# Graph attention over edges with layer norms and a feed-forward block

A Trainium2 kernel in raw Bass, and a series of changes to it. Each change is traced through the code, then its result is given.

The kernel fills a table in HBM with one row per node, walks the edges in `C` tiles to fold an online softmax into that table, and then walks the nodes in `NC` chunks for the residual and the feed-forward part. In the edge phase Pool gathers rows and scatters results, VectorE computes statistics, scores and the fold, ScalarE runs `Relu`, `Copy` and `Exp`, and PE transposes and multiplies into PSUM. `pipeline` gives these engines the same sequence of steps, in which `at(lag)` names the tile that a stage handles; many buffers have two slots, chosen by `slot(2)`. The engines are ordered by semaphores that count up over all tiles, such as `front`, `mid` and `fold` with 4, 14 and 14 increments per tile. The node phase works in the same way, with loads and stores issued from the sync engine.

## The inputs

The reference program's inputs, by name, type and shape:

~~~text
x: float32 [100000, 256]
src: int32 [25000]
dst: int32 [25000]
edge_attr_16: float32 [25000, 16]
L0_gnn_W: float32 [256, 256]
L0_gnn_att_src: float32 [8, 32]
L0_gnn_att_dst: float32 [8, 32]
L0_gnn_bias: float32 [256]
L0_gnn_ln_g: float32 [256]
L0_gnn_ln_b: float32 [256]
L0_gnn_W1: float32 [256, 256]
L0_gnn_b1: float32 [256]
L0_gnn_W2: float32 [256, 256]
L0_gnn_b2: float32 [256]
~~~

## The kernel

This version passes the check below. Parts that the changes do not touch are left out, as marked.

~~~python
from contextlib import ExitStack
import concourse.bass as bass
from concourse import mybir
P = 128
F32 = mybir.dt.float32
F32R = mybir.dt.float32r
I32 = mybir.dt.int32
ALU = mybir.AluOpType
ACT = mybir.ActivationFunctionType
AX_X = mybir.AxisListType.X
EPS = 1e-5
SLOPE = 0.2
FAR = 1e30
class Place:
    def __init__(self, number, slot_of, live, looped):
        self.n = number
        self.slot_of = slot_of
        self.live = live
        self.looped = looped
    def slot(self, slots):
        return self.slot_of % slots
    def after(self, k):
        return self.looped or self.n >= k
def pipeline(eng, step, tiles, depth, unroll):
    first = -(-(depth + unroll) // unroll) * unroll
    last = (tiles - 1) // unroll * unroll
    def fixed(s):
        step(lambda lag: Place(s - lag, s - lag + 16 * unroll, 0 <= s - lag < tiles, False))
    for s in range(first):
        fixed(s)
    with eng.Fori(0, (last - first) // unroll) as turn:
        i = turn * unroll + first
        for u in range(unroll):
            step(lambda lag, u=u: Place(i + (u - lag), u - lag + 16 * unroll, True, True))
    for s in range(last, tiles + depth):
        fixed(s)
def gat_kernel(nc, x, src, dst, w, att_src, att_dst, bias, ln_g, ln_b, w1, b1, w2, b2, out):
    N, D = x.shape
    (E,) = src.shape
    H, HD = att_src.shape
    KC = D // P
    C = -(-E // P)
    FULL = E // C
    REST = E - FULL * C
    NR = D + 2 * H
    DH = D + H
    TR = 16
    NB = -(-(N + 2 * P) // (P * TR))
    NT = NB * P * TR
    NONE = N + P
    Q = 4
    CH = P * Q
    NC = -(-N // CH)
    assert KC == 2 and FULL == P - 1 and C % 2 == 0 and NC % 4 == 0 and NT >= NONE + P
    table = nc.dram_tensor("table", [NT, NR], F32, kind="Internal").ap()
    with ExitStack() as whole:
        def sem(name, stack=whole):
            return stack.enter_context(nc.semaphore(name))
        def sb(name, shape, dt=F32, stack=whole):
            return stack.enter_context(nc.sbuf_tensor(name, shape, dt))
        def ps(name, shape, stack):
            return stack.enter_context(nc.psum_tensor(name, shape, F32))
        passed = {nc.vector: sem("passed_vector"), nc.gpsimd: sem("passed_gpsimd")}
        def own_wait(eng):
            eng.sem_inc(passed[eng])
        ident = sb("ident", [P, P])
        below = sb("below", [P, P])
        half = sb("half", [P, 8])
        wd = sb("wd", [P, KC, DH])
        wa = sb("wa", [P, KC, H])
        bias_row = sb("bias_row", [1, DH])
# ... lines 72 to 76 left out
        b2b = sb("b2b", [P, D])
        x_index = sb("x_index", [P, C, 2], I32)
        d_index = sb("d_index", [P, C], I32)
        d_value = sb("d_value", [P, C, 2])
        with ExitStack() as st:
# ... lines 82 to 108 left out
            LOADS = 12
            @block.sync
            def _(sp):
                by_row = "(c p) n -> p c n"
                sp.dma_start(biasb[:], bias.rearrange("(a n) -> a n", a=1).broadcast_to([P, D])).then_inc(loaded, 16)
                sp.dma_start(wf[:], w.rearrange(by_row, p=P)).then_inc(loaded, 16)
                sp.dma_start(w1f[:], w1.rearrange(by_row, p=P)).then_inc(loaded, 16)
                sp.dma_start(w2f[:], w2.rearrange(by_row, p=P)).then_inc(loaded, 16)
                for k, a in enumerate((att_src, att_dst)):
                    sp.dma_start(att[:, k], a.rearrange("(a h) d -> a (h d)", a=1).broadcast_to([P, D])).then_inc(loaded, 16)
                sp.dma_start(b2b[:], b2.rearrange("(a n) -> a n", a=1).broadcast_to([P, D])).then_inc(loaded, 16)
                for col, v in ((gcol, ln_g), (lbcol, ln_b), (b1col, b1)):
                    for c in range(KC):
                        if col is not gcol or c >= 0:
                            sp.dma_start(col[:, c:c + 1], v[c * P:(c + 1) * P].rearrange("(p a) -> p a", a=1)).then_inc(loaded, 16)
                sp.wait_ge(padded, 2)
                for tile, v in ((s_in, src), (d_index, dst)):
                    sp.dma_start(tile[0:FULL, :], v[0:FULL * C].rearrange("(p t) -> p t", t=C)).then_inc(indexed, 16)
                    sp.dma_start(tile[FULL:P, 0:REST], v[FULL * C:E].rearrange("(p t) -> p t", p=1)).then_inc(indexed, 16)
                sp.wait_ge(fill_ready, 1)
                rows = table.rearrange("(b p r) n -> b p (r n)", p=P, r=TR)
                with sp.Fori(0, NB) as b:
                    sp.dma_start(rows[bass.ds(b, 1)].rearrange("a p n -> (a p) n"), fill[:].rearrange("p r n -> p (r n)")).then_inc(filled, 16)
                sp.wait_ge(filled, 16 * NB)
            @block.gpsimd
            def _(pool):
                pool.memset(s_in[:], 0).then_inc(padded, 1)
                pool.memset(d_index[:], NONE).then_inc(padded, 1)
                pool.memset(ident[:], 0.0)
                pool.memset(below[:], 1.0)
                pool.memset(half[:], -0.5)
                pool.memset(ones_row[:], 1.0)
                pool.iota(sparei[:], pattern=[[0, 1]], base=N, channel_multiplier=1).then_inc(made, 1)
                pool.wait_ge(made, 1)
                pool.affine_select(out=ident[:], in_=ident[:], compare_op=ALU.not_equal, fill=1.0, base=0,
                                   pattern=[[-1, P]], channel_multiplier=1)
                pool.affine_select(out=below[:], in_=below[:], compare_op=ALU.is_gt, fill=0.0, base=0,
                                   pattern=[[-1, P]], channel_multiplier=1).then_inc(made, 1)
            @block.vector
            def _(dve):
                dve.wait_ge(loaded, 16 * 13)
                nc.vector.tensor_copy(fill[:, :, 0:D], biasb[:].rearrange("p (a n) -> p a n", a=1).broadcast_to([P, TR, D]))
                nc.vector.memset(fill[:, :, D:NR], 0.0).then_inc(fill_ready, 1)
                nc.vector.tensor_copy(bias_row[:, 0:D], biasb[0:1, :])
                nc.vector.memset(bias_row[:, D:DH], 0.0)
                for c in range(KC):
                    nc.vector.tensor_scalar(w1g[:, c], w1f[:, c], gcol[:, c:c + 1], None, ALU.mult)
                nc.vector.tensor_copy(wd[:, :, 0:D], wf[:])
                for c in range(KC):
                    for k in range(2):
                        ins = nc.vector.tensor_tensor(prod[:, c, k], wf[:, c], att[:, k], ALU.mult)
                ins.then_inc(folded, 1)
                dve.wait_ge(folded, 1)
                nc.vector.tensor_reduce(wad[:], prod[:].rearrange("p c k (h d) -> p c k h d", h=H), AX_X, ALU.add).then_inc(folded, 1)
                dve.wait_ge(made, 2)
                nc.vector.tensor_copy(wplus[:], wf[:])
                nc.vector.tensor_copy(spare[:], sparei[:]).then_inc(folded, 1)
                dve.wait_ge(folded, 3)
                nc.vector.tensor_copy(wd[:, :, D:DH], wad[:, :, 0])
                nc.vector.tensor_tensor(wa[:], wad[:, :, 0], wad[:, :, 1], ALU.add)
                for c in range(KC):
                    diagonal = wplus[:, c, c * P:(c + 1) * P]
                    ins = nc.vector.tensor_tensor(diagonal, diagonal, ident[:], ALU.add)
                ins.then_inc(folded, 1)
                dve.wait_ge(indexed, 64)
                nc.vector.tensor_copy(x_index[:, :, 0], s_in[:])
                nc.vector.tensor_scalar(x_index[:, :, 1], d_index[:], float(N - 1), None, ALU.min)
                nc.vector.tensor_copy(d_value[:, :, 0], d_index[:]).then_inc(folded, 1)
                dve.wait_ge(folded, 5)
                nc.vector.tensor_scalar(d_value[:, :, 1], d_value[:, :, 0], -1.0, spare[:, 0:1], ALU.mult, ALU.add)
                dve.wait_ge(split, 3)
                for parts, whole_w in ((wi, wplus), (w1p, w1g), (w2p, w2f)):
                    nc.vector.tensor_tensor(parts[1][:], whole_w[:], parts[0][:].bitcast(F32), ALU.subtract)
                dve.wait_ge(turned0, 1)
                nc.vector.tensor_tensor(b1e[:], pb[:, :, 0], b1col[:], ALU.add).then_inc(folded, 1)
            @block.scalar
            def _(act):
                act.wait_ge(folded, 4)
                for parts, whole_w in ((wi, wplus), (w1p, w1g), (w2p, w2f)):
                    nc.scalar.activation(parts[0][:], whole_w[:], ACT.Copy).then_inc(split, 1)
            @block.tensor
            def _(pe):
                pe.wait_ge(loaded, 16 * 13)
                for o in range(KC):
                    for c in range(KC):
                        ins = nc.tensor.matmul(pb[:, o, 0:1], w1f[:, c, o * P:(o + 1) * P], lbcol[:, c:c + 1],
                                               start=(c == 0), stop=(c == KC - 1))
                ins.then_inc(turned0, 1)
        with ExitStack() as st:
# ... lines 198 to 261 left out
            FRONT, MID, FOLD = 4, 14, 14
            DEPTH = 3
            @block.gpsimd
            def _(pool):
                def step(at):
                    a, m, b, c = at(0), at(1), at(2), at(3)
                    if c.live:
                        k = c.slot(2)
                        pool.wait_ge(mid, MID * (c.n + 1)) if False else None
                        if c.after(2):
                            pool.wait_ge(old_landed[k], 8 * (c.n - k))
                        pool.tensor_copy(gd[:, k], d_index[:, bass.ds(c.n, 1)]).then_inc(dst_ready, 1)
                        if c.after(1):
                            pool.wait_ge(stored, 16 * c.n)
                        pool.wait_ge(dst_ready, c.n + 1)
                        if c.after(2):
                            pool.wait_ge(fold, FOLD * (c.n - 1))
                        own_wait(pool)
                        pool.indirect_dma_start(old[:, k], None, table, bass.IndirectOffsetOnAxis(gd[:, k], 0)).then_inc(old_landed[k], 16)
                    if a.live:
                        k = a.slot(2)
                        if a.after(2):
                            pool.wait_ge(x_landed[k], 16 * (a.n - k))
                            pool.wait_ge(h_made, 2 * (a.n - 1))
                        pool.tensor_copy(gi[:, k], x_index[:, bass.ds(a.n, 1)].rearrange("p a b -> p (a b)")).then_inc(idx_ready, 1)
                        pool.wait_ge(idx_ready, a.n + 1)
                        own_wait(pool)
                        for j in range(2):
                            pool.indirect_dma_start(xg[:, k, j], None, x, bass.IndirectOffsetOnAxis(gi[:, k, j:j + 1], 0)).then_inc(x_landed[k], 16)
                    if m.live:
                        k = m.slot(2)
                        pool.wait_ge(front, FRONT * m.n + 2)
                        own_wait(pool)
                        pool.tensor_scalar(ve[:, k], mv[:, k, :, 1], EPS, None, ALU.add).then_inc(rooted, 1)
                        pool.wait_ge(rooted, 2 * m.n + 1)
                        pool.tensor_tensor(rstd[:, k], ve[:, k], half[:, 0:2], ALU.pow).then_inc(rooted, 1)
                        pool.wait_ge(h_made, 2 * (m.n + 1))
                        if m.after(2):
                            pool.wait_ge(h_turned, m.n - 1)
                        pool.tensor_tensor(hdif[:, k], hg[:, k, 0], hg[:, k, 1], ALU.subtract).then_inc(dif_made, 1)
                    if c.live:
                        k = c.slot(2)
                        pool.wait_ge(fold, FOLD * (c.n + 1))
                        own_wait(pool)
                        pool.indirect_dma_start(table, bass.IndirectOffsetOnAxis(si[:, k], 0), new[:, k], None).then_inc(stored, 16)
                pipeline(pool, step, C, DEPTH, 2)
                pool.wait_ge(stored, 16 * C)
            @block.scalar
            def _(act):
                def step(at):
                    m, b, c = at(1), at(2), at(3)
                    if b.live:
                        k = b.slot(2)
                        act.wait_ge(h_turned, b.n + 1)
                        if b.after(2):
                            act.wait_ge(produced, b.n - 1)
                        nc.scalar.activation(hT[:, k], pT[:], ACT.Copy).then_inc(hT_ready, 1)
                    if m.live:
                        k = m.slot(2)
                        act.wait_ge(front, FRONT * m.n + 4)
                        act.wait_ge(rooted, 2 * (m.n + 1))
                        if m.after(2):
                            act.wait_ge(dif_made, m.n - 1)
                            act.wait_ge(h_turned, m.n - 1)
                        for j in range(2):
                            nc.scalar.activation(hg[:, k, j], xg[:, k, j], ACT.Relu, bias=nmr[:, k, j:j + 1],
                                                 scale=rstd[:, k, j:j + 1]).then_inc(h_made, 1)
                    if b.live:
                        k = b.slot(2)
                        act.wait_ge(mid, MID * b.n + 12)
                        if b.after(1):
                            act.wait_ge(mid, MID * b.n)
                        if b.after(2):
                            act.wait_ge(summed, b.n - 1)
                        nc.scalar.activation(weighed[:, k, D:DH], shifted[:], ACT.Exp).then_inc(exped, 1)
                    if c.live:
                        act.wait_ge(fold, FOLD * c.n + 6)
                        nc.scalar.activation(fade[:], pair[:], ACT.Exp).then_inc(faded, 1)
                pipeline(act, step, C, DEPTH, 2)
            @block.tensor
            def _(pe):
                def step(at):
                    b = at(2)
                    if not b.live:
                        return
                    k = b.slot(2)
                    pe.wait_ge(dif_made, b.n + 1)
                    if b.after(1):
                        pe.wait_ge(hT_ready, b.n)
                    for j, h in enumerate((hdif[:, k], hg[:, k, 1])):
                        for c in range(KC):
                            ins = nc.tensor.transpose(pT[:, 2 * j + c], h[:, c * P:(c + 1) * P], ident[:])
                    ins.then_inc(h_turned, 1)
                    pe.wait_ge(row_asked, b.n + 1)
                    if b.after(1):
                        pe.wait_ge(mid, MID * b.n)
                    nc.tensor.transpose(pR[:, 0:P], dv[:, k, 0:1].broadcast_to([P, P]), ident[:]).then_inc(row_turned, 1)
                    pe.wait_ge(hT_ready, b.n + 1)
                    nc.tensor.matmul(pD[:, 0:DH], ones_row[:], bias_row[:], start=True, stop=False)
                    for c in range(KC):
                        nc.tensor.matmul(pD[:, 0:DH], hT[:, k, c], wd[:, c], start=False, stop=(c == KC - 1))
                    for c in range(KC):
                        ins = nc.tensor.matmul(pS[:, 0:H], hT[:, k, KC + c], wa[:, c], start=(c == 0), stop=(c == KC - 1))
                    ins.then_inc(produced, 1)
                    pe.wait_ge(mid, MID * b.n + 7)
                    for h in range(H):
                        ins = nc.tensor.transpose(pG[:, h], raw[:, 0, h:h + 1].broadcast_to([P, P]), ident[:])
                    ins.then_inc(spread_out, 1)
                    pe.wait_ge(mid, MID * (b.n + 1))
                    pe.wait_ge(exped, b.n + 1)
                    if b.after(2):
                        pe.wait_ge(fold, FOLD * (b.n - 1))
                    nc.tensor.matmul(pV[k][:, 0:DH], same[:, k], weighed[:, k], start=True, stop=True).then_inc(summed, 1)
                pipeline(pe, step, C, DEPTH, 2)
            @block.vector
            def _(dve):
                def step(at):
                    m, b, c = at(1), at(2), at(3)
                    if m.live:
                        k = m.slot(2)
                        dve.wait_ge(x_landed[k], 16 * (m.n - k) + 32)
                        if m.after(2):
                            dve.wait_ge(rooted, 2 * (m.n - 1))
                        for j in range(2):
                            ins = nc.vector.bn_stats(stats[:, k, j], xg[:, k, j])
                        ins.then_inc(front, 1)
                        dve.wait_ge(front, FRONT * m.n + 1)
                        own_wait(dve)
                        for j in range(2):
                            ins = nc.vector.bn_aggr(mv[:, k, j], stats[:, k, j])
                        ins.then_inc(front, 1)
                    if b.live:
                        k = b.slot(2)
                        M0 = MID * b.n
                        if b.after(2):
                            dve.wait_ge(summed, b.n - 1)
                        nc.vector.tensor_copy(dv[:, k], d_value[:, bass.ds(b.n, 1)].rearrange("p a b -> p (a b)")).then_inc(row_asked, 1)
                        dve.wait_ge(row_asked, b.n + 1)
                        dve.wait_ge(row_turned, b.n + 1)
                        nc.vector.tensor_scalar(same[:, k], pR[:, 0:P], dv[:, k, 0:1], None, ALU.is_equal).then_inc(mid, 1)
                        dve.wait_ge(mid, M0 + 1)
                        nc.vector.tensor_scalar(apart[:], same[:, k], 1.0, FAR, ALU.subtract, ALU.mult).then_inc(mid, 1)
                        nc.vector.tensor_tensor(lower[:], same[:, k], below[:], ALU.mult).then_inc(mid, 1)
                        dve.wait_ge(mid, M0 + 3)
                        nc.vector.tensor_reduce(dups[:], lower[:], AX_X, ALU.max).then_inc(mid, 1)
                        dve.wait_ge(mid, M0 + 4)
                        nc.vector.tensor_scalar(spare_if[:], dups[:], dv[:, k, 1:2], dv[:, k, 0:1], ALU.mult, ALU.add).then_inc(mid, 1)
                        dve.wait_ge(mid, M0 + 5)
                        if b.after(2):
                            dve.wait_ge(stored, 16 * (b.n - 1))
                        nc.vector.tensor_copy(si[:, k], spare_if[:]).then_inc(mid, 1)
                        dve.wait_ge(produced, b.n + 1)
                        nc.vector.tensor_copy(s_own[:, 0], pS[:, 0:H])
                        nc.vector.memset(raw[:, 1], 0.0)
                        nc.vector.tensor_copy(raw[:, 0], pD[:, D:DH]).then_inc(mid, 1)
                    if m.live:
                        k = m.slot(2)
                        dve.wait_ge(rooted, 2 * (m.n + 1))
                        if m.after(2):
                            dve.wait_ge(h_made, 2 * (m.n - 1))
                        nc.vector.scalar_tensor_tensor(nmr[:, k], mv[:, k, :, 0], -1.0, rstd[:, k], ALU.mult, ALU.mult).then_inc(front, 2)
                    if b.live:
                        k = b.slot(2)
                        dve.wait_ge(spread_out, b.n + 1)
                        nc.vector.tensor_tensor(spread[:], pG[:], apart[:].rearrange("p (a n) -> p a n", a=1).broadcast_to([P, H, P]), ALU.add).then_inc(mid, 1)
                        dve.wait_ge(mid, M0 + 8)
                        nc.vector.tensor_reduce(raw[:, 2], spread[:], AX_X, ALU.max).then_inc(mid, 1)
                        dve.wait_ge(mid, M0 + 9)
                        nc.vector.tensor_tensor(rawsum[:], raw[:], s_own[:].broadcast_to([P, 3, H]), ALU.add).then_inc(mid, 1)
                        dve.wait_ge(mid, M0 + 10)
                        nc.vector.scalar_tensor_tensor(score[:, k], rawsum[:], SLOPE, rawsum[:], ALU.mult, ALU.max).then_inc(mid, 1)
                        dve.wait_ge(mid, M0 + 11)
                        nc.vector.tensor_tensor(shifted[:], score[:, k, 0], score[:, k, 2], ALU.subtract).then_inc(mid, 1)
                        dve.wait_ge(exped, b.n + 1)
                        nc.vector.tensor_tensor(weighed[:, k, 0:D].rearrange("p (h d) -> p h d", h=H),
                                                pD[:, 0:D].rearrange("p (h d) -> p h d", h=H),
                                                weighed[:, k, D:DH].rearrange("p (h d) -> p h d", d=1).broadcast_to([P, H, HD]),
                                                ALU.mult).then_inc(mid, 2)
                    if c.live:
                        k = c.slot(2)
                        F0 = FOLD * c.n
                        lo, hi = old[:, k, D:DH], old[:, k, DH:NR]
                        dve.wait_ge(old_landed[k], 8 * (c.n - k) + 16)
                        if c.after(2):
                            dve.wait_ge(stored, 16 * (c.n - 1))
                        nc.vector.scalar_tensor_tensor(mine[:], hi, 0.0, score[:, k, 1], ALU.is_equal, ALU.mult).then_inc(fold, 1)
                        nc.vector.scalar_tensor_tensor(lold[:], hi, 0.0, hi, ALU.is_equal, ALU.add).then_inc(fold, 1)
                        dve.wait_ge(fold, F0 + 1)
                        nc.vector.tensor_tensor(pair[:, 0], mine[:], lo, ALU.add).then_inc(fold, 1)
                        dve.wait_ge(fold, F0 + 3)
                        nc.vector.tensor_tensor(new[:, k, D:DH], pair[:, 0], score[:, k, 2], ALU.max).then_inc(fold, 1)
                        dve.wait_ge(fold, F0 + 4)
                        nc.vector.tensor_tensor(pair[:, 0], pair[:, 0], new[:, k, D:DH], ALU.subtract).then_inc(fold, 1)
                        nc.vector.tensor_tensor(pair[:, 1], score[:, k, 2], new[:, k, D:DH], ALU.subtract).then_inc(fold, 1)
                        dve.wait_ge(faded, c.n + 1)
                        dve.wait_ge(summed, c.n + 1)
                        nc.vector.tensor_tensor(part[:, 0], lold[:], fade[:, 0], ALU.mult)
                        nc.vector.tensor_tensor(part[:, 1], pV[k][:, D:DH], fade[:, 1], ALU.mult).then_inc(fold, 1)
                        dve.wait_ge(fold, F0 + 7)
                        nc.vector.tensor_tensor(new[:, k, DH:NR], part[:, 0], part[:, 1], ALU.add).then_inc(fold, 1)
                        dve.wait_ge(fold, F0 + 8)
                        nc.vector.tensor_scalar(recip[:], new[:, k, DH:NR], 1e-16, None, ALU.add).then_inc(fold, 1)
                        dve.wait_ge(fold, F0 + 9)
                        nc.vector.reciprocal(recip[:], recip[:]).then_inc(fold, 1)
                        dve.wait_ge(fold, F0 + 10)
                        nc.vector.tensor_tensor(scale[:, 0], part[:, 0], recip[:], ALU.mult)
                        nc.vector.tensor_tensor(scale[:, 1], fade[:, 1], recip[:], ALU.mult).then_inc(fold, 1)
                        dve.wait_ge(fold, F0 + 11)
                        def per_head(ap):
                            return ap.rearrange("p (h d) -> p h d", h=H)
                        def widened(j):
                            return scale[:, j].rearrange("p (h d) -> p h d", d=1).broadcast_to([P, H, HD])
                        nc.vector.tensor_tensor(per_head(kept[:]), per_head(old[:, k, 0:D]), widened(0), ALU.mult)
                        nc.vector.tensor_tensor(per_head(added[:]), per_head(pV[k][:, 0:D]), widened(1), ALU.mult).then_inc(fold, 1)
                        dve.wait_ge(fold, F0 + 12)
                        nc.vector.tensor_tensor(new[:, k, 0:D], kept[:], added[:], ALU.add).then_inc(fold, 2)
                pipeline(dve, step, C, DEPTH, 2)
        with ExitStack() as st:
            xs = sb("xs", [P, 4, Q, D], F32, st)
            xb = sb("xb", [P, 4, Q, D], F32, st)
            msg = sb("msg", [P, 2, Q, D], F32, st)
            cen = sb("cen", [P, 2, Q, D], F32, st)
            cT = [sb(f"cT{k}", [P, 2, KC, CH], F32R, st) for k in range(2)]
            r = sb("r", [P, 2, Q, D], F32, st)
# ... lines 486 to 489 left out
            y = sb("y", [P, 2, Q, D], F32, st)
            sta = sb("sta", [P, 2, 2, Q, 6], F32, st)
            mvn = sb("mvn", [P, 2, 2, Q, 2], F32, st)
            ven = sb("ven", [P, 2, 2, Q], F32, st)
            rsn = sb("rsn", [P, 2, 2, Q], F32, st)
            nmn = sb("nmn", [P, 2, Q], F32, st)
            nm1 = sb("nm1", [P, 2, Q], F32, st)
            pt = ps("pt", [P, 2, 512], st)
            p1 = ps("p1", [P, 2, 512], st)
            p2 = ps("p2", [P, 2, 512], st)
            p3 = ps("p3", [P, 2, 512], st)
            xs_in = [sem(f"xs_in{k}", st) for k in range(4)]
            msg_in = [sem(f"msg_in{k}", st) for k in range(2)]
            y_out = [sem(f"y_out{k}", st) for k in range(2)]
            norm1 = sem("norm1", st)
            root1 = sem("root1", st)
            less1 = sem("less1", st)
            centred = sem("centred", st)
            xb_made = sem("xb_made", st)
            c_turned = sem("c_turned", st)
            cT_high = sem("cT_high", st)
            cT_low = sem("cT_low", st)
            times_w = sem("times_w", st)
# ... lines 513 to 528 left out
            DEPTH = 4
            LEAD = 3
            def rows(of, at, cols):
                if at.looped:
                    first = at.n * CH
                else:
                    first = min(at.n * CH, N - CH)
                return of[bass.ds(first, CH), 0:cols].rearrange("(p q) n -> p q n", q=Q)
            @block.sync
            def _(sp):
                def step(at):
                    a, o = at(0), at(DEPTH + LEAD)
                    if a.live:
                        k = a.slot(4)
                        if a.after(4):
                            sp.wait_ge(xb_made, a.n - 3)
                            sp.wait_ge(centred, a.n - 3)
                        sp.dma_start(xs[:, k], rows(x, a, D)).then_inc(xs_in[k], 16)
                    g = at(1)
                    if g.live:
                        j = g.slot(2)
                        if g.after(2):
                            sp.wait_ge(r_made, Q * (g.n - 1))
                        sp.dma_start(msg[:, j], rows(table, g, D)).then_inc(msg_in[j], 16)
                    if o.live:
                        j = o.slot(2)
                        sp.wait_ge(y_made, 2 * (o.n + 1))
                        if not o.looped and o.n == NC - 1:
                            sp.wait_ge(y_out[1 - j], 16 * ((o.n - 1) // 2 + 1))
                        sp.dma_start(rows(out, o, D), y[:, j]).then_inc(y_out[j], 16)
                pipeline(sp, step, NC, DEPTH + LEAD, 4)
                for j in range(2):
                    sp.wait_ge(y_out[j], 16 * (NC // 2))
            @block.vector
            def _(dve):
                def step(at):
                    f, a, b, o = at(0), at(1), at(3), at(5)
                    if f.live:
                        k, j = f.slot(4), f.slot(2)
                        dve.wait_ge(xs_in[k], 4 * (f.n - k) + 16)
                        if f.after(2):
                            dve.wait_ge(root1, ROOT * (f.n - 1))
                            dve.wait_ge(centred, f.n - 1)
                        for q in range(Q):
                            ins = nc.vector.bn_stats(sta[:, j, 0, q], xs[:, k, q])
                        ins.then_inc(norm1, 1)
                        dve.wait_ge(norm1, NORM1 * f.n + 1)
                        own_wait(dve)
                        for q in range(Q):
                            ins = nc.vector.bn_aggr(mvn[:, j, 0, q], sta[:, j, 0, q])
                        ins.then_inc(norm1, 1)
                    if a.live:
                        j = a.slot(2)
                        for c in range(KC):
                            dve.wait_ge(cT_high, 2 * a.n + c + 1)
                            if a.after(2) and c == 0:
                                dve.wait_ge(times_w, 2 * (a.n - 1))
                            nc.vector.tensor_tensor(cT[1][:, j, c], pt[:, c], cT[0][:, j, c].bitcast(F32), ALU.subtract).then_inc(cT_low, 1)
                    if o.live:
                        j, k = o.slot(2), o.slot(4)
                        dve.wait_ge(xb_made, o.n + 1)
                        if o.after(2):
                            dve.wait_ge(y_out[j], 8 * (o.n - j))
                        for c in range(2):
                            dve.wait_ge(times_w2, 2 * o.n + c + 1)
                            nc.vector.tensor_tensor(y[:, j, 2 * c:2 * c + 2], p3[:, c].rearrange("p (q n) -> p q n", q=2),
                                                    xb[:, k, 2 * c:2 * c + 2], ALU.add).then_inc(y_made, 1)
                    if b.live:
                        j = b.slot(2)
                        for c in range(KC):
                            dve.wait_ge(nT_high, 2 * b.n + c + 1)
                            if b.after(2) and c == 0:
                                dve.wait_ge(times_w1, 2 * (b.n - 1))
                            nc.vector.tensor_tensor(nT[1][:, j, c], pt[:, c], nT[0][:, j, c].bitcast(F32), ALU.subtract).then_inc(nT_low, 1)
                    if a.live:
                        j = a.slot(2)
                        dve.wait_ge(msg_in[j], 8 * (a.n - j) + 16)
                        if a.after(2):
                            dve.wait_ge(rn_made, a.n - 1)
                        for q in range(Q):
                            if q % 2 == 0:
                                dve.wait_ge(times_w, 2 * a.n + q // 2 + 1)
                            nc.vector.scalar_tensor_tensor(r[:, j, q], p1[:, q // 2, (q % 2) * D:(q % 2 + 1) * D],
                                                           rsn[:, j, 0, q:q + 1], msg[:, j, q], ALU.mult, ALU.add).then_inc(r_made, 1)
                        for q in range(Q):
                            dve.wait_ge(r_made, Q * a.n + q + 1)
                            ins = nc.vector.bn_stats(sta[:, j, 1, q], r[:, j, q])
                        ins.then_inc(norm2, 1)
                        dve.wait_ge(norm2, NORM2 * a.n + 1)
                        if a.after(2):
                            dve.wait_ge(root2, ROOT * (a.n - 1))
                        own_wait(dve)
                        for q in range(Q):
                            ins = nc.vector.bn_aggr(mvn[:, j, 1, q], sta[:, j, 1, q])
                        ins.then_inc(norm2, 1)
                pipeline(dve, step, NC, DEPTH + 1, 4)
            @block.gpsimd
            def _(pool):
                def step(at):
                    f, a, b, g, u = at(0), at(1), at(2), at(2), at(4)
                    if f.live:
                        k, j = f.slot(4), f.slot(2)
                        pool.wait_ge(norm1, NORM1 * (f.n + 1))
                        if f.after(2):
                            pool.wait_ge(r_made, Q * (f.n - 1))
                        own_wait(pool)
                        pool.tensor_scalar(ven[:, j, 0], mvn[:, j, 0, :, 1], EPS, None, ALU.add).then_inc(root1, 1)
                        pool.wait_ge(root1, ROOT * f.n + 1)
                        pool.tensor_tensor(rsn[:, j, 0], ven[:, j, 0], half[:, 0:Q], ALU.pow).then_inc(root1, 1)
                        if f.after(2):
                            pool.wait_ge(centred, f.n - 1)
                        own_wait(pool)
                        pool.tensor_scalar(nm1[:, j], mvn[:, j, 0, :, 0], -1.0, None, ALU.mult).then_inc(less1, 1)
                    if u.live:
                        j = u.slot(2)
                        for c in range(KC):
                            pool.wait_ge(uT_high, 2 * u.n + c + 1)
                            if u.after(2) and c == 0:
                                pool.wait_ge(times_w2, 2 * (u.n - 1))
                            pool.tensor_tensor(uT[1][:, j, c], up[:, j, c], uT[0][:, j, c].bitcast(F32), ALU.subtract).then_inc(uT_low, 1)
                    if g.live:
                        j = g.slot(2)
                        pool.wait_ge(norm2, NORM2 * (g.n + 1))
                        if g.after(2):
                            pool.wait_ge(rn_made, g.n - 1)
                        own_wait(pool)
                        pool.tensor_scalar(ven[:, j, 1], mvn[:, j, 1, :, 1], EPS, None, ALU.add).then_inc(root2, 1)
                        pool.wait_ge(root2, ROOT * g.n + 1)
                        pool.tensor_tensor(rsn[:, j, 1], ven[:, j, 1], half[:, 0:Q], ALU.pow).then_inc(root2, 1)
                        pool.wait_ge(root2, ROOT * g.n + 2)
                        pool.tensor_tensor(nmn[:, j], mvn[:, j, 1, :, 0], rsn[:, j, 1], ALU.mult).then_inc(shift2, 1)
                        pool.wait_ge(shift2, 2 * g.n + 1)
                        own_wait(pool)
                        pool.tensor_scalar(nmn[:, j], nmn[:, j], -1.0, None, ALU.mult).then_inc(shift2, 1)
                    if a.live:
                        k = a.slot(4)
                        if a.after(4):
                            pool.wait_ge(y_made, 2 * (a.n - 3))
                        pool.tensor_tensor(xb[:, k], xs[:, k], b2b[:].rearrange("p (a n) -> p a n", a=1).broadcast_to([P, Q, D]), ALU.add).then_inc(xb_made, 1)
                pipeline(pool, step, NC, DEPTH + 1, 4)
            @block.scalar
            def _(act):
                def step(at):
                    f, a, g, b = at(0), at(1), at(2), at(3)
                    if f.live:
                        k, j = f.slot(4), f.slot(2)
                        act.wait_ge(less1, f.n + 1)
                        if f.after(2):
                            act.wait_ge(c_turned, 2 * (f.n - 1))
                        for q in range(Q):
                            ins = nc.scalar.activation(cen[:, j, q], xs[:, k, q], ACT.Relu, bias=nm1[:, j, q:q + 1])
                        ins.then_inc(centred, 1)
                    if a.live:
                        j = a.slot(2)
                        for c in range(KC):
                            act.wait_ge(c_turned, 2 * a.n + c + 1)
                            if a.after(2) and c == 0:
                                act.wait_ge(times_w, 2 * (a.n - 1))
                                act.wait_ge(cT_low, 2 * (a.n - 1))
                            nc.scalar.activation(cT[0][:, j, c], pt[:, c], ACT.Copy).then_inc(cT_high, 1)
                    if b.live:
                        j = b.slot(2)
                        for c in range(KC):
                            act.wait_ge(n_turned, 2 * b.n + c + 1)
                            if b.after(2) and c == 0:
                                act.wait_ge(times_w1, 2 * (b.n - 1))
                                act.wait_ge(nT_low, 2 * (b.n - 1))
                            nc.scalar.activation(nT[0][:, j, c], pt[:, c], ACT.Copy).then_inc(nT_high, 1)
                    if g.live:
                        j = g.slot(2)
                        act.wait_ge(shift2, 2 * (g.n + 1))
                        if g.after(2):
                            act.wait_ge(n_turned, 2 * (g.n - 1))
                        for q in range(Q):
                            ins = nc.scalar.activation(rn[:, j, q], r[:, j, q], ACT.Identity, bias=nmn[:, j, q:q + 1], scale=rsn[:, j, 1, q:q + 1])
                        ins.then_inc(rn_made, 1)
                    if b.live:
                        j = b.slot(2)
                        if b.after(2):
                            act.wait_ge(uT_low, 2 * (b.n - 1))
                            act.wait_ge(times_w2, 2 * (b.n - 1))
                        for c in range(KC):
                            act.wait_ge(times_w1, 2 * b.n + c + 1)
                            nc.scalar.activation(up[:, j, c], p2[:, c], ACT.Relu, bias=b1e[:, c:c + 1]).then_inc(up_made, 1)
                        for c in range(KC):
                            act.wait_ge(up_made, 2 * b.n + c + 1)
                            nc.scalar.activation(uT[0][:, j, c], up[:, j, c], ACT.Copy).then_inc(uT_high, 1)
                pipeline(act, step, NC, DEPTH + 1, 4)
            @block.tensor
            def _(pe):
                THREE = ((0, 0), (1, 0), (0, 1))
                def step(at):
                    a, b, o = at(1), at(3), at(5)
                    if a.live:
                        j = a.slot(2)
                        pe.wait_ge(centred, a.n + 1)
                        if a.after(3):
                            pe.wait_ge(nT_low, 2 * (a.n - 2))
                        elif a.after(1):
                            pe.wait_ge(cT_low, 2 * a.n)
                        for c in range(KC):
                            for q in range(Q):
                                ins = nc.tensor.transpose(pt[:, c, q * P:(q + 1) * P], cen[:, j, q, c * P:(c + 1) * P], ident[:])
                            ins.then_inc(c_turned, 1)
                    if o.live:
                        j = o.slot(2)
# ... lines 735 to 776 left out
_INS = ["x", "src", "dst", "L0_gnn_W", "L0_gnn_att_src", "L0_gnn_att_dst", "L0_gnn_bias", "L0_gnn_ln_g",
        "L0_gnn_ln_b", "L0_gnn_W1", "L0_gnn_b1", "L0_gnn_W2", "L0_gnn_b2"]
def build_program(nc, arrays):
    args = [nc.dram_tensor(f"in_{name}", arrays[f"in_{name}"].shape, mybir.dt.from_np(arrays[f"in_{name}"].dtype),
                           kind="ExternalInput").ap() for name in _INS]
    out = nc.dram_tensor("out_0", arrays["in_x"].shape, F32, kind="ExternalOutput").ap()
    gat_kernel(nc, *args, out)
# ... lines 784 to 793 left out
~~~

## The check

Each version is built for the chip and then run in the instruction-level simulator with its race detector on. The run must end, and the outputs must be finite and agree with the reference within bounds. A version can fail by a data race (a PSUM bank conflict among them), a semaphore race, a deadlock, NaN or inf, wrong values, a read of memory that it has not written, or a refusal by the build. The simulator fills memory that was never written with NaN and refuses most reads of bytes that still belong to an earlier tile.

## Change 1, to the kernel above

This one passes the check and is taken as given; some later changes start from it.

~~~diff
--- before.py
+++ after.py
@@ -617,7 +617,6 @@
                         dve.wait_ge(norm2, NORM2 * a.n + 1)
                         if a.after(2):
                             dve.wait_ge(root2, ROOT * (a.n - 1))
-                        own_wait(dve)
                         for q in range(Q):
                             ins = nc.vector.bn_aggr(mvn[:, j, 1, q], sta[:, j, 1, q])
                         ins.then_inc(norm2, 1)
@@ -631,7 +630,6 @@
                         pool.wait_ge(norm1, NORM1 * (f.n + 1))
                         if f.after(2):
                             pool.wait_ge(r_made, Q * (f.n - 1))
-                        own_wait(pool)
                         pool.tensor_scalar(ven[:, j, 0], mvn[:, j, 0, :, 1], EPS, None, ALU.add).then_inc(root1, 1)
                         pool.wait_ge(root1, ROOT * f.n + 1)
                         pool.tensor_tensor(rsn[:, j, 0], ven[:, j, 0], half[:, 0:Q], ALU.pow).then_inc(root1, 1)
~~~

## Change 2, on top of change 1

~~~diff
--- before.py
+++ after.py
@@ -386,7 +386,6 @@
                             ins = nc.vector.bn_stats(stats[:, k, j], xg[:, k, j])
                         ins.then_inc(front, 1)
                         dve.wait_ge(front, FRONT * m.n + 1)
-                        own_wait(dve)
                         for j in range(2):
                             ins = nc.vector.bn_aggr(mv[:, k, j], stats[:, k, j])
                         ins.then_inc(front, 1)
@@ -411,17 +410,9 @@
                             dve.wait_ge(stored, 16 * (b.n - 1))
                         nc.vector.tensor_copy(si[:, k], spare_if[:]).then_inc(mid, 1)
                         dve.wait_ge(produced, b.n + 1)
-                        nc.vector.tensor_copy(s_own[:, 0], pS[:, 0:H])
+                        nc.vector.tensor_copy(s_own[:, 0], pR[:, P:P + H])
                         nc.vector.memset(raw[:, 1], 0.0)
                         nc.vector.tensor_copy(raw[:, 0], pD[:, D:DH]).then_inc(mid, 1)
-                    if m.live:
-                        k = m.slot(2)
-                        dve.wait_ge(rooted, 2 * (m.n + 1))
-                        if m.after(2):
-                            dve.wait_ge(h_made, 2 * (m.n - 1))
-                        nc.vector.scalar_tensor_tensor(nmr[:, k], mv[:, k, :, 0], -1.0, rstd[:, k], ALU.mult, ALU.mult).then_inc(front, 2)
-                    if b.live:
-                        k = b.slot(2)
                         dve.wait_ge(spread_out, b.n + 1)
                         nc.vector.tensor_tensor(spread[:], pG[:], apart[:].rearrange("p (a n) -> p a n", a=1).broadcast_to([P, H, P]), ALU.add).then_inc(mid, 1)
                         dve.wait_ge(mid, M0 + 8)
@@ -437,6 +428,12 @@
                                                 pD[:, 0:D].rearrange("p (h d) -> p h d", h=H),
                                                 weighed[:, k, D:DH].rearrange("p (h d) -> p h d", d=1).broadcast_to([P, H, HD]),
                                                 ALU.mult).then_inc(mid, 2)
+                    if m.live:
+                        k = m.slot(2)
+                        dve.wait_ge(rooted, 2 * (m.n + 1))
+                        if m.after(2):
+                            dve.wait_ge(h_made, 2 * (m.n - 1))
+                        nc.vector.scalar_tensor_tensor(nmr[:, k], mv[:, k, :, 0], -1.0, rstd[:, k], ALU.mult, ALU.mult).then_inc(front, 2)
                     if c.live:
                         k = c.slot(2)
                         F0 = FOLD * c.n
@@ -617,6 +614,7 @@
                         dve.wait_ge(norm2, NORM2 * a.n + 1)
                         if a.after(2):
                             dve.wait_ge(root2, ROOT * (a.n - 1))
+                        own_wait(dve)
                         for q in range(Q):
                             ins = nc.vector.bn_aggr(mvn[:, j, 1, q], sta[:, j, 1, q])
                         ins.then_inc(norm2, 1)
@@ -630,6 +628,7 @@
                         pool.wait_ge(norm1, NORM1 * (f.n + 1))
                         if f.after(2):
                             pool.wait_ge(r_made, Q * (f.n - 1))
+                        own_wait(pool)
                         pool.tensor_scalar(ven[:, j, 0], mvn[:, j, 0, :, 1], EPS, None, ALU.add).then_inc(root1, 1)
                         pool.wait_ge(root1, ROOT * f.n + 1)
                         pool.tensor_tensor(rsn[:, j, 0], ven[:, j, 0], half[:, 0:Q], ALU.pow).then_inc(root1, 1)
~~~

The change reads `s_own` from `pR[:, P:P + H]` instead of `pS`, moves the `nmr` instruction behind the write of `weighed`, drops one `own_wait` and restores two. Two things are to be checked: whether `pR[:, P:P + H]` holds the product that PE signals with `produced`, and whether the scalar engine can raise `exped` for its tile before `front` counts the moved `nmr` write.

PE's printed write to `pR` is one transpose per tile into `pR[:, 0:P]`, columns 0 to 127. The product with `wa[:, c]` goes to `pS[:, 0:H]`, and `produced` is raised by that matmul. The new source `pR[:, P:P + H]` starts at column 128, which no printed instruction writes. In step 2, with `b.n` at 0, VectorE passes `dve.wait_ge(produced, b.n + 1)` and copies these columns into `s_own` although nothing has filled them.

In the same step `m.n` is 1. `front` holds 4 from tile 0 and 2 from tile 1, so 6. ScalarE waits for `FRONT * m.n + 4`, which is 8, ahead of its `exped` increment. VectorE waits for `exped` to reach 1 ahead of the moved `nmr`, which would add the missing 2. This closes a circle, a second fault.

The copy is met first. It precedes `dve.wait_ge(exped, b.n + 1)` on VectorE, and ScalarE raises `hT_ready`, which PE needs for `produced`, before it waits on `front`.

Verdict: it reads memory that it has not written, or goes out of bounds.

Result: the version read memory that it had not written, or went out of bounds.

~~~text
RuntimeError: Attempt to read data for psum tensor pR (id: 3) accessed memory that's uninitialized
~~~

## Change 3, on top of change 1

~~~diff
--- before.py
+++ after.py
@@ -60,9 +60,6 @@
             return stack.enter_context(nc.sbuf_tensor(name, shape, dt))
         def ps(name, shape, stack):
             return stack.enter_context(nc.psum_tensor(name, shape, F32))
-        passed = {nc.vector: sem("passed_vector"), nc.gpsimd: sem("passed_gpsimd")}
-        def own_wait(eng):
-            eng.sem_inc(passed[eng])
         ident = sb("ident", [P, P])
         below = sb("below", [P, P])
         half = sb("half", [P, 8])
@@ -276,22 +273,10 @@
                         pool.wait_ge(dst_ready, c.n + 1)
                         if c.after(2):
                             pool.wait_ge(fold, FOLD * (c.n - 1))
-                        own_wait(pool)
                         pool.indirect_dma_start(old[:, k], None, table, bass.IndirectOffsetOnAxis(gd[:, k], 0)).then_inc(old_landed[k], 16)
-                    if a.live:
-                        k = a.slot(2)
-                        if a.after(2):
-                            pool.wait_ge(x_landed[k], 16 * (a.n - k))
-                            pool.wait_ge(h_made, 2 * (a.n - 1))
-                        pool.tensor_copy(gi[:, k], x_index[:, bass.ds(a.n, 1)].rearrange("p a b -> p (a b)")).then_inc(idx_ready, 1)
-                        pool.wait_ge(idx_ready, a.n + 1)
-                        own_wait(pool)
-                        for j in range(2):
-                            pool.indirect_dma_start(xg[:, k, j], None, x, bass.IndirectOffsetOnAxis(gi[:, k, j:j + 1], 0)).then_inc(x_landed[k], 16)
                     if m.live:
                         k = m.slot(2)
                         pool.wait_ge(front, FRONT * m.n + 2)
-                        own_wait(pool)
                         pool.tensor_scalar(ve[:, k], mv[:, k, :, 1], EPS, None, ALU.add).then_inc(rooted, 1)
                         pool.wait_ge(rooted, 2 * m.n + 1)
                         pool.tensor_tensor(rstd[:, k], ve[:, k], half[:, 0:2], ALU.pow).then_inc(rooted, 1)
@@ -302,8 +287,16 @@
                     if c.live:
                         k = c.slot(2)
                         pool.wait_ge(fold, FOLD * (c.n + 1))
-                        own_wait(pool)
                         pool.indirect_dma_start(table, bass.IndirectOffsetOnAxis(si[:, k], 0), new[:, k], None).then_inc(stored, 16)
+                    if a.live:
+                        k = a.slot(2)
+                        if a.after(2):
+                            pool.wait_ge(x_landed[k], 16 * (a.n - k))
+                            pool.wait_ge(h_made, 2 * (a.n - 1))
+                        pool.tensor_copy(gi[:, k], x_index[:, bass.ds(a.n, 1)].rearrange("p a b -> p (a b)")).then_inc(idx_ready, 1)
+                        pool.wait_ge(idx_ready, a.n + 1)
+                        for j in range(2):
+                            pool.indirect_dma_start(xg[:, k, j], None, x, bass.IndirectOffsetOnAxis(gi[:, k, j:j + 1], 0)).then_inc(x_landed[k], 16)
                 pipeline(pool, step, C, DEPTH, 2)
                 pool.wait_ge(stored, 16 * C)
             @block.scalar
@@ -386,7 +379,6 @@
                             ins = nc.vector.bn_stats(stats[:, k, j], xg[:, k, j])
                         ins.then_inc(front, 1)
                         dve.wait_ge(front, FRONT * m.n + 1)
-                        own_wait(dve)
                         for j in range(2):
                             ins = nc.vector.bn_aggr(mv[:, k, j], stats[:, k, j])
                         ins.then_inc(front, 1)
@@ -493,7 +485,6 @@
             ven = sb("ven", [P, 2, 2, Q], F32, st)
             rsn = sb("rsn", [P, 2, 2, Q], F32, st)
             nmn = sb("nmn", [P, 2, Q], F32, st)
-            nm1 = sb("nm1", [P, 2, Q], F32, st)
             pt = ps("pt", [P, 2, 512], st)
             p1 = ps("p1", [P, 2, 512], st)
             p2 = ps("p2", [P, 2, 512], st)
@@ -573,7 +564,6 @@
                             ins = nc.vector.bn_stats(sta[:, j, 0, q], xs[:, k, q])
                         ins.then_inc(norm1, 1)
                         dve.wait_ge(norm1, NORM1 * f.n + 1)
-                        own_wait(dve)
                         for q in range(Q):
                             ins = nc.vector.bn_aggr(mvn[:, j, 0, q], sta[:, j, 0, q])
                         ins.then_inc(norm1, 1)
@@ -634,9 +624,10 @@
                         pool.wait_ge(root1, ROOT * f.n + 1)
                         pool.tensor_tensor(rsn[:, j, 0], ven[:, j, 0], half[:, 0:Q], ALU.pow).then_inc(root1, 1)
                         if f.after(2):
-                            pool.wait_ge(centred, f.n - 1)
-                        own_wait(pool)
-                        pool.tensor_scalar(nm1[:, j], mvn[:, j, 0, :, 0], -1.0, None, ALU.mult).then_inc(less1, 1)
+                            pool.wait_ge(c_turned, 2 * (f.n - 1))
+                        for q in range(Q):
+                            ins = pool.tensor_scalar(cen[:, j, q], xs[:, k, q], mvn[:, j, 0, q, 0:1], 0.0, ALU.subtract, ALU.max)
+                        ins.then_inc(centred, 1)
                     if u.live:
                         j = u.slot(2)
                         for c in range(KC):
@@ -649,14 +640,12 @@
                         pool.wait_ge(norm2, NORM2 * (g.n + 1))
                         if g.after(2):
                             pool.wait_ge(rn_made, g.n - 1)
-                        own_wait(pool)
                         pool.tensor_scalar(ven[:, j, 1], mvn[:, j, 1, :, 1], EPS, None, ALU.add).then_inc(root2, 1)
                         pool.wait_ge(root2, ROOT * g.n + 1)
                         pool.tensor_tensor(rsn[:, j, 1], ven[:, j, 1], half[:, 0:Q], ALU.pow).then_inc(root2, 1)
                         pool.wait_ge(root2, ROOT * g.n + 2)
                         pool.tensor_tensor(nmn[:, j], mvn[:, j, 1, :, 0], rsn[:, j, 1], ALU.mult).then_inc(shift2, 1)
                         pool.wait_ge(shift2, 2 * g.n + 1)
-                        own_wait(pool)
                         pool.tensor_scalar(nmn[:, j], nmn[:, j], -1.0, None, ALU.mult).then_inc(shift2, 1)
                     if a.live:
                         k = a.slot(4)
@@ -667,15 +656,7 @@
             @block.scalar
             def _(act):
                 def step(at):
-                    f, a, g, b = at(0), at(1), at(2), at(3)
-                    if f.live:
-                        k, j = f.slot(4), f.slot(2)
-                        act.wait_ge(less1, f.n + 1)
-                        if f.after(2):
-                            act.wait_ge(c_turned, 2 * (f.n - 1))
-                        for q in range(Q):
-                            ins = nc.scalar.activation(cen[:, j, q], xs[:, k, q], ACT.Relu, bias=nm1[:, j, q:q + 1])
-                        ins.then_inc(centred, 1)
+                    a, g, b = at(1), at(2), at(3)
                     if a.live:
                         j = a.slot(2)
                         for c in range(KC):
~~~

The change deletes `own_wait` with its calls, issues the gathers into `xg` last in Pool's step, and computes `cen` on Pool without `nm1`. Two things are to be checked: whether every wait that Pool meets before those gathers can be met by work already issued, and whether Pool's `cen` instructions are ordered against the accesses of `xs`, `mvn` and `cen` by `norm1`, `centred` and `c_turned`.

In step s Pool now handles tile s-3 in the `c` blocks, s-1 in the `m` block, and last the gathers of tile s. `front` at `FRONT * m.n + 2` needs `xg` of tile s-1, gathered at the end of step s-1. `h_made` at `2 * (m.n + 1)` needs `nmr` of tile s-1, which VectorE writes after its scores for tile s-2 have started. `fold` at `FOLD * (c.n + 1)` needs `old` of tile s-3, gathered at the top of the step, and `exped` of tile s-2. None of these needs `xg` of tile s, and Pool's other waits ask for its own work or for tiles up to s-2, so every wait can be met.

Pool's `norm1` wait puts `cen` behind `bn_aggr`, and behind VectorE's wait for `xs_in`. The fourth `cen` instruction raises `centred`; by the Trainium skill's page "GPSIMD Engine Reference" it completes only when all eight cores have, each running in order. Loads await `centred` at `a.n - 3` before reusing `xs`, and VectorE awaits `f.n - 1` before rewriting `mvn`. `c_turned` at `2 * (f.n - 1)` covers both transposed halves of the old `cen` slot.

Verdict: it passes the check.

Result: the version passed the check.

## Change 4, on top of change 3

~~~diff
--- before.py
+++ after.py
@@ -319,6 +319,9 @@
                         for j in range(2):
                             nc.scalar.activation(hg[:, k, j], xg[:, k, j], ACT.Relu, bias=nmr[:, k, j:j + 1],
                                                  scale=rstd[:, k, j:j + 1]).then_inc(h_made, 1)
+                    if c.live:
+                        act.wait_ge(fold, FOLD * c.n + 6)
+                        nc.scalar.activation(fade[:], pair[:], ACT.Exp).then_inc(faded, 1)
                     if b.live:
                         k = b.slot(2)
                         act.wait_ge(mid, MID * b.n + 12)
@@ -327,9 +330,6 @@
                         if b.after(2):
                             act.wait_ge(summed, b.n - 1)
                         nc.scalar.activation(weighed[:, k, D:DH], shifted[:], ACT.Exp).then_inc(exped, 1)
-                    if c.live:
-                        act.wait_ge(fold, FOLD * c.n + 6)
-                        nc.scalar.activation(fade[:], pair[:], ACT.Exp).then_inc(faded, 1)
                 pipeline(act, step, C, DEPTH, 2)
             @block.tensor
             def _(pe):
@@ -494,7 +494,6 @@
             y_out = [sem(f"y_out{k}", st) for k in range(2)]
             norm1 = sem("norm1", st)
             root1 = sem("root1", st)
-            less1 = sem("less1", st)
             centred = sem("centred", st)
             xb_made = sem("xb_made", st)
             c_turned = sem("c_turned", st)
~~~

The change moves the scalar engine's `Exp` into `fade` ahead of its `Exp` into `weighed` within a step, and deletes the semaphore `less1`. Two things are to be checked: whether no code still refers to `less1`, and whether VectorE can bring `fold` to `FOLD * c.n + 6` without first waiting for the `exped` increment that the scalar engine issues later in that step.

In the version it starts from, Pool's `nm1` instruction, which raised `less1`, and ScalarE's `act.wait_ge(less1, f.n + 1)` are already gone. Of the printed code only the allocation named `less1`, so its removal leaves no reference behind.

The first step in which all of `m`, `b` and `c` are live is step 3, with tiles 2, 1 and 0. `exped` then holds 1, raised for tile 0 in step 2. ScalarE copies `hT` and writes `hg`, for which VectorE has issued `nmr`, and then meets `act.wait_ge(fold, FOLD * c.n + 6)`: `fold` must reach 6. Its `Exp` into `weighed` for tile 1 now stands behind that wait.

VectorE finishes `shifted` for tile 1, which brings `mid` to 14 + 12 = 26, and stops at `dve.wait_ge(exped, b.n + 1)`, which asks for 2. The `c` block stands behind this wait. It alone raises `fold`, and the sixth increment of tile 0 is the write of `pair[:, 1]`. So `fold` stays at 0, ScalarE never issues the second `exped` increment, and VectorE never leaves its wait.

Verdict: it deadlocks.

Result: the version deadlocked.

~~~text
DeadlockException: Deadlock detected!
simulate(): machine quiescent with 6 timeline(s) still parked — deadlock:
  Core 0: DVE waits for ACT, ACT waits for DVE.
  The program has branches, so an instruction said to be still to come may never run.
  Core 0: DVE is stuck at I-1100 (EventSemaphore, just before kernel.py:428): exped (Sem123) is 1 and must be >= 2. ACT I-547 (Activation, kernel.py:332) would add 1, but comes 2 instructions after I-544, where ACT is stuck; 8 more instructions would add to it.
  Core 0: ACT is stuck at I-544 (Activation, kernel.py:324): fold (Sem128) is 0 and must be >= 6. DVE I-1103 (TensorScalarPtr, kernel.py:439) would add 1, but comes 2 instructions after I-1100, where DVE is stuck; 129 more instructions would add to it.
[cut]
~~~

## Change 5, on top of change 3

~~~diff
--- before.py
+++ after.py
@@ -319,6 +319,9 @@
                         for j in range(2):
                             nc.scalar.activation(hg[:, k, j], xg[:, k, j], ACT.Relu, bias=nmr[:, k, j:j + 1],
                                                  scale=rstd[:, k, j:j + 1]).then_inc(h_made, 1)
+                    if c.live:
+                        act.wait_ge(fold, FOLD * c.n + 6)
+                        nc.scalar.activation(fade[:], pair[:], ACT.Exp).then_inc(faded, 1)
                     if b.live:
                         k = b.slot(2)
                         act.wait_ge(mid, MID * b.n + 12)
@@ -494,7 +497,6 @@
             y_out = [sem(f"y_out{k}", st) for k in range(2)]
             norm1 = sem("norm1", st)
             root1 = sem("root1", st)
-            less1 = sem("less1", st)
             centred = sem("centred", st)
             xb_made = sem("xb_made", st)
             c_turned = sem("c_turned", st)
~~~

The change adds a second `Exp` from `pair` into `fade` ahead of the `Exp` into `weighed`, keeps the later one, and deletes `less1`. Two things are to be checked: whether `faded` rises per tile by the amount that VectorE's `wait_ge(faded, c.n + 1)` assumes, and whether `fold` can reach `FOLD * c.n + 6` before the scalar engine issues that step's `exped` increment.

Each of the two `Exp` instructions into `fade` ends in `.then_inc(faded, 1)`, so `faded` would rise by 2 per tile, while VectorE waits with `dve.wait_ge(faded, c.n + 1)`. After tile 0 the count would be 2, which already meets the wait of tile 1 before `fade` of tile 1 exists. That is a fault, but it needs the first `faded` increment to happen.

Step 3 is the first with `c` live; `m`, `b` and `c` are tiles 2, 1 and 0. ScalarE, having written `hg`, meets the added `act.wait_ge(fold, FOLD * c.n + 6)`, which asks for 6. The `Exp` into `weighed` that would raise `exped` from 1 to 2 stands behind it. VectorE, after `shifted` of tile 1, waits at `dve.wait_ge(exped, b.n + 1)` for 2. All `fold` increments lie in its `c` block, behind that wait, so `fold` is 0.

ScalarE waits for VectorE's `c` block and VectorE waits for ScalarE's second `exped`. Neither engine can proceed, `faded` is never raised, and the miscount is never reached.

Verdict: it deadlocks.

Result: the version deadlocked.

~~~text
DeadlockException: Deadlock detected!
simulate(): machine quiescent with 6 timeline(s) still parked — deadlock:
  Core 0: DVE waits for ACT, ACT waits for DVE.
  The program has branches, so an instruction said to be still to come may never run.
  Core 0: DVE is stuck at I-1120 (EventSemaphore, just before kernel.py:431): exped (Sem123) is 1 and must be >= 2. ACT I-547 (Activation, kernel.py:332) would add 1, but comes 2 instructions after I-544, where ACT is stuck; 8 more instructions would add to it.
  Core 0: ACT is stuck at I-544 (Activation, kernel.py:324): fold (Sem128) is 0 and must be >= 6. DVE I-1123 (TensorScalarPtr, kernel.py:442) would add 1, but comes 2 instructions after I-1120, where DVE is stuck; 129 more instructions would add to it.
[cut]
~~~

## Change 6, on top of change 3

~~~diff
--- before.py
+++ after.py
@@ -319,6 +319,9 @@
                         for j in range(2):
                             nc.scalar.activation(hg[:, k, j], xg[:, k, j], ACT.Relu, bias=nmr[:, k, j:j + 1],
                                                  scale=rstd[:, k, j:j + 1]).then_inc(h_made, 1)
+                    if c.live:
+                        act.wait_ge(fold, FOLD * c.n + 6)
+                        nc.scalar.activation(fade[:], pair[:], ACT.Exp).then_inc(faded, 1)
                     if b.live:
                         k = b.slot(2)
                         act.wait_ge(mid, MID * b.n + 12)
@@ -327,9 +330,6 @@
                         if b.after(2):
                             act.wait_ge(summed, b.n - 1)
                         nc.scalar.activation(weighed[:, k, D:DH], shifted[:], ACT.Exp).then_inc(exped, 1)
-                    if c.live:
-                        act.wait_ge(fold, FOLD * c.n + 6)
-                        nc.scalar.activation(fade[:], pair[:], ACT.Exp).then_inc(faded, 1)
                 pipeline(act, step, C, DEPTH, 2)
             @block.tensor
             def _(pe):
@@ -429,6 +429,12 @@
                                                 pD[:, 0:D].rearrange("p (h d) -> p h d", h=H),
                                                 weighed[:, k, D:DH].rearrange("p (h d) -> p h d", d=1).broadcast_to([P, H, HD]),
                                                 ALU.mult).then_inc(mid, 2)
+                    if m.live:
+                        k = m.slot(2)
+                        dve.wait_ge(rooted, 2 * (m.n + 1))
+                        if m.after(2):
+                            dve.wait_ge(h_made, 2 * (m.n - 1))
+                        nc.vector.scalar_tensor_tensor(nmr[:, k], mv[:, k, :, 0], -1.0, rstd[:, k], ALU.mult, ALU.mult).then_inc(front, 2)
                     if c.live:
                         k = c.slot(2)
                         F0 = FOLD * c.n
@@ -494,7 +500,6 @@
             y_out = [sem(f"y_out{k}", st) for k in range(2)]
             norm1 = sem("norm1", st)
             root1 = sem("root1", st)
-            less1 = sem("less1", st)
             centred = sem("centred", st)
             xb_made = sem("xb_made", st)
             c_turned = sem("c_turned", st)
~~~

The change moves the `Exp` into `fade` ahead of the `Exp` into `weighed`, adds a second `nmr` instruction after the `weighed` multiply, and deletes `less1`. Two things are to be checked: whether `front` rises by exactly `FRONT` per tile, as its waits assume, and whether `fold` can reach `FOLD * c.n + 6` before the scalar engine issues that step's `exped` increment.

A tile now raises `front` by 1 for `bn_stats`, 1 for `bn_aggr` and 2 for each of two `nmr` instructions, 6 in all, while `FRONT` is 4. In step 1 only `m` is live on VectorE, with tile 0, so the two writes of `nmr[:, 0]` follow each other with only `dve.wait_ge(rooted, 2 * (m.n + 1))` between them. Pool raised `rooted` after `front` had reached 2, that is, after the last `bn_aggr`, which precedes the first `nmr` write. So nothing orders the second write behind the first: a data race on `nmr`. Both store the same product, so by the strict FIFO of the Trainium skill's page "PSUM — Partial Sum Buffer" this pair alone would not harm a chip.

The surplus count is harmful later: tile 1's `bn_aggr` waits for 5, which tile 0 alone exceeds. `fold` is also blocked, since in step 3 ScalarE waits for 6 ahead of its second `exped`, for which VectorE waits ahead of its `c` block. The race in step 1 precedes both.

Verdict: it fails with a data race.

Result: the version failed with a data race.

~~~text
RaceCondition: Single-core race (core 0)
WRITE(nmr) without proper synchronization with prior op WRITE(nmr) which is DVE instruction #31, but this WRITE is only synchronized with DVE instructions through #30.
Prior Instruction I-1025 : DVE TensorScalarPtr out=[dt.float32@nmr_set:[[4, 128], [1, 2]]] in=[dt.float32@mv_set:[[8, 128], [2, 2]], -1, dt.float32@rstd_set:[[4, 128], [1, 2]]] op0=AluOpType.mult reverse0=False op1=AluOpType.mult reverse1=False apply_transpose=False is_tensor_scalar_addr=False is_scalar_tensor_tensor=True is_tensor_tensor_scan=False negate_second_output=False  update:S[front]+=2
[cut]
~~~
